# Routing threshold kept in a PSUM column, GpSimd elementwise work cut into shorter instructions, and two routing scalings folded into neighbouring VectorE operations

A Trainium2 kernel in raw Bass, reviewed for correctness before it was run.

## The reference

~~~python
import numpy as np
import jax
import jax.numpy as jnp
def _softmax(x, axis=-1):
    return jax.nn.softmax(x, axis=axis)
def _gelu(x):
    return jax.nn.gelu(x, approximate=True)
def _silu(x):
    return jax.nn.silu(x)
def _sigmoid(x):
    return jax.nn.sigmoid(x)
def _layernorm(x, axis=-1, eps=1e-05):
    m = jnp.mean(x, axis=axis, keepdims=True)
    v = jnp.var(x, axis=axis, keepdims=True)
    return (x - m) / jnp.sqrt(v + eps)
def _scatter_add(tgt, idx, src, axis=0):
    return tgt.at[idx].add(src)
def _segment_sum(src, seg, n):
    return jax.ops.segment_sum(src, seg, n)
kernel_name = 'mk_prb_d1_jaxref_r4_d2ff12'
def setup_inputs(seed: int=0):
    np.random.seed(seed)
    _w = jnp.asarray
    def _L0_attn_setup():
        import jax, jax.numpy as jnp
        import numpy as np
        B, S, E, H = (2, 512, 256, 16)
        D = E // H
        NEG_INF = -1e+30
        def alibi_slopes(n_head):
            return jnp.asarray([2.0 ** (-8.0 * (i + 1) / n_head) for i in range(n_head)], dtype=jnp.float32)
        key = jax.random.key(seed)
        ks = jax.random.split(key, 5)
        scale = 0.02
        return {'x': jax.random.normal(ks[0], (B, S, E), dtype=jnp.float32), 'W_kqv': jax.random.normal(ks[1], (E, 3 * E), dtype=jnp.float32) * scale, 'b_kqv': jnp.zeros((3 * E,), dtype=jnp.float32), 'W_proj': jax.random.normal(ks[2], (E, E), dtype=jnp.float32) * scale, 'b_proj': jnp.zeros((E,), dtype=jnp.float32), 'slopes': alibi_slopes(H)}
    _L0_attn_in = _L0_attn_setup()
    def _L0_ffn_setup():
        import jax, jax.numpy as jnp
        import numpy as np
        key = jax.random.key(seed)
        k0, k1, k2, k3 = jax.random.split(key, 4)
        B, S, D, F, E = (8, 512, 256, 512, 8)
        x = jax.random.normal(k0, (B, S, D), dtype=jnp.float32)
        Wg = jax.random.normal(k1, (D, E), dtype=jnp.float32) * 0.02
        W1 = jax.random.normal(k2, (E, D, F), dtype=jnp.float32) * 0.02
        W2 = jax.random.normal(k3, (E, F, D), dtype=jnp.float32) * 0.02
        return {'x': x, 'Wg': Wg, 'W1': W1, 'W2': W2}
    _L0_ffn_in = _L0_ffn_setup()
    _d = {'L0_attn_x': _L0_attn_in['x'], 'L0_attn_W_kqv': _L0_attn_in['W_kqv'], 'L0_attn_b_kqv': _L0_attn_in['b_kqv'], 'L0_attn_W_proj': _L0_attn_in['W_proj'], 'L0_attn_b_proj': _L0_attn_in['b_proj'], 'L0_attn_slopes': _L0_attn_in['slopes'], 'L0_ffn_Wg': _L0_ffn_in['Wg'], 'L0_ffn_W1': _L0_ffn_in['W1'], 'L0_ffn_W2': _L0_ffn_in['W2']}
    _x0 = _d['L0_attn_x']
    _d['L0_attn_x'] = jax.random.normal(jax.random.fold_in(jax.random.key(seed), 1), (8, 512, 256), dtype=_x0.dtype)
    del _x0
    return _d
def reference(L0_attn_x, L0_attn_W_kqv, L0_attn_b_kqv, L0_attn_W_proj, L0_attn_b_proj, L0_attn_slopes, L0_ffn_Wg, L0_ffn_W1, L0_ffn_W2):
    def _L0_attn_ref(x, W_kqv, b_kqv, W_proj, b_proj, slopes):
        import jax, jax.numpy as jnp
        import numpy as np
        B, S, E, H = (2, 512, 256, 16)
        D = E // H
        NEG_INF = -1e+30
        def alibi_slopes(n_head):
            return jnp.asarray([2.0 ** (-8.0 * (i + 1) / n_head) for i in range(n_head)], dtype=jnp.float32)
        b, s, e = x.shape
        kqv = x @ W_kqv + b_kqv
        k, q, v = jnp.split(kqv, 3, axis=-1)
        k = k.reshape(b, s, H, D)
        q = q.reshape(b, s, H, D)
        v = v.reshape(b, s, H, D)
        attn = jnp.einsum('bqhd,bkhd->bhqk', q, k) * (1.0 / jnp.sqrt(jnp.float32(D)))
        i = jnp.arange(s)[:, None]
        j = jnp.arange(s)[None, :]
        rel = (j - i).astype(jnp.float32)
        bias = slopes[:, None, None] * jnp.tril(rel)
        bias = jnp.where(j > i, NEG_INF, bias)
        attn = jax.nn.softmax(attn + bias[None], axis=-1)
        y = jnp.einsum('bhqk,bkhd->bqhd', attn, v).reshape(b, s, e)
        return y @ W_proj + b_proj
    def _L0_ffn_ref(x, Wg, W1, W2):
        import jax, jax.numpy as jnp
        import numpy as np
        B, S, D = x.shape
        E = Wg.shape[1]
        T = B * S
        cap = max(1, T // E)
        xt = x.reshape(T, D)
        logits = xt @ Wg
        probs = jax.nn.softmax(logits, axis=-1)
        pT = probs.T
        _, top_idx = jax.lax.top_k(pT, cap)
        sel = jnp.zeros((E, T), dtype=bool).at[jnp.arange(E)[:, None], top_idx].set(True)
        masked = jnp.where(sel, pT, -jnp.inf)
        assigned = sel.any(axis=0)
        tok2exp = jnp.where(assigned, jnp.argmax(masked, axis=0), jnp.argmax(pT, axis=0))
        weights = jnp.take_along_axis(probs, tok2exp[:, None], axis=1)[:, 0]
        out = jnp.zeros_like(xt)
        for e in range(E):
            gate = jnp.where(tok2exp == e, weights, 0.0)
            h = jax.nn.gelu(xt @ W1[e], approximate=False) @ W2[e]
            out = out + gate[:, None] * h
        return out.reshape(B, S, D)
    x = L0_attn_x
    xn = _layernorm(x, axis=-1)
    x = x + _L0_attn_ref(xn, L0_attn_W_kqv, L0_attn_b_kqv, L0_attn_W_proj, L0_attn_b_proj, L0_attn_slopes) + _L0_ffn_ref(xn, L0_ffn_Wg, L0_ffn_W1, L0_ffn_W2)
    return x
_drawn_inputs = setup_inputs
def setup_inputs(seed=0):
    import zlib
    import numpy as np
    out = dict(_drawn_inputs(seed))
    spreads = {'L0_attn_b_kqv': (0.0, 0.278), 'L0_attn_b_proj': (0.0, 0.1)}
    factors = {'L0_ffn_Wg': 4.0, 'L0_ffn_W1': 3.803, 'L0_ffn_W2': 3.721, 'L0_attn_slopes': 2.909}
    for name, (base, spread) in spreads.items():
        noise = np.random.default_rng([zlib.crc32(name.encode()), seed]).standard_normal(out[name].shape)
        drawn = base * np.exp(spread * noise) if base else spread * noise
        out[name] = jnp.asarray(drawn.astype(out[name].dtype))
    for name, factor in factors.items():
        out[name] = (out[name] * factor).astype(out[name].dtype)
    return out
~~~

## The kernel before

This version passed the check below.

Parts that the change does not touch are left out, as marked.

~~~python
from contextlib import ExitStack
import concourse.bass as bass
from concourse import mybir
F32, F16, BF16 = mybir.dt.float32, mybir.dt.float16, mybir.dt.bfloat16
I32, U32 = mybir.dt.int32, mybir.dt.uint32
U8 = mybir.dt.uint8
ALU = mybir.AluOpType
ACT = mybir.ActivationFunctionType
AX = mybir.AxisListType.X
P = 128
B, S, E, H, D = 8, 512, 256, 16, 16
T = B * S
NT = T // P
TB = S // P
EC = E // P
X, FF = 8, 512
FC = FF // P
CAP = T // X
SLOTS = 8
AHEAD = 4
OUT_BANKS = (4, 6, 5, 7)
HID_BANKS = (2, 0)
PAIRS = len(HID_BANKS)
HID = 3
ROWS_FIRST = 3
ROWS_EARLY = 4
TILES = NT + X
WORK = TILES - 1
HG = 4
NG = H // HG
NP = H // 2
WS = 256.0
WQ = 16.0
SCORE = 1.0 / (4.0 * WQ * WQ)
POS = 32.0
SHIFT = 32768.0
NEG = -1e30 / SCORE
FAR_Q = -60000.0
EPS = 1e-5
HALF = 64
R_DATA = 3
BLOCKS = 3
ROWS = BLOCKS * D
R_SHIFT = R_DATA + ROWS
R_FREE = R_SHIFT + 2
QROWS = ROWS + 2
FARS = HALF - R_FREE
FAR = -(-S // (2 * FARS + 1))
MID = 256
VW = D + 1
ROW = 2 * E + 4
BITS = 30
ROUTED = 4
SCATTERS = [(5, 2), (5, 3), (6, 0), (6, 1), (6, 2), (6, 3), (7, 0), (7, 1)]
PER_EXPERT = NT // X
FILLS = 10
TURNED = 6 * NG
HALVES = 3
NO_TOKEN = 1 << 20
UNITS = [((0, 3),), ((1, 3),), ((0, 2), (0, 0)), ((1, 2), (1, 0)), ((0, 1), (1, 1))]
NU = len(UNITS)
PIECES = [(0, (0,)), (1, (0,)), (0, (1, 3)), (1, (1, 3)), (None, (2,))]
PARTS = [(c, j) for c in range(2) for j in range(len(PIECES))]
NSJ = len(PARTS)
SLOTS_ROW = NSJ * NG
LEAD = 10
MASKED = 7
V_LAST = SLOTS_ROW * (B - 1)
LAST_BANKS = (4, 5, 0, 1, 2, 3)
STEPS = [(0, u) for u in (1, 8, 15, 22, 29, 36)] + [(n, u) for n in range(1, ROUTED) for u in (2, 8, 14)]
at_slot = lambda n, u: (n + u // SLOTS_ROW, u % SLOTS_ROW // NSJ, u % NSJ)
COUNT_AT = {at_slot(n, u): it for it, (n, u) in enumerate(STEPS)}
TOTAL_AT = {at_slot(n, u + 5): it for it, (n, u) in enumerate(STEPS)}
TAKE_AT = {at_slot(n, u + 6): it for it, (n, u) in enumerate(STEPS)}
assert 2 * len(STEPS) == BITS
UNITS_BY = lambda n, u: min((n * SLOTS_ROW + u + LEAD) // 2, NU * NG * (B - 1))
UNITS_AT = lambda n, u: range(UNITS_BY(n, u) if n + u else 0, UNITS_BY(n, u + 1))
TURN = SLOTS_ROW - LEAD + 1
PROJECT = {(2, 7): 0, (2, 9): 1, (3, 4): 2, (3, 7): 3}
RESIDUAL = {(2, 8): 0, (3, 0): 1, (3, 5): 2, (3, 8): 3}
W_AT = (0, 512, 1024, 896)
W_ALL = 1280
PIECES_AT = {3: (0,), 6: (1, 2, 3)}
PIECES_LAST = {5: (0,), 7: (1, 2, 3)}
NQ = 4
def layer(nc, x, w_kqv, b_kqv, w_proj, b_proj, slopes, wg, w1, w2, out):
    x_t = x.rearrange("b (t p) e -> b p t e", p=P)
    qk_d = [nc.dram_tensor(f"{n}_parts", [B, 2, r, NP * S], F16, kind="Internal").ap() for n, r in (("k", ROWS), ("q", QROWS))]
    xa_d = nc.dram_tensor("x_plus_attention", [T, E], F32, kind="Internal").ap()
    ws_d = nc.dram_tensor("expert_parts", [X, P, 2, 2, 1024], F16, kind="Internal").ap()
    xs_d = nc.dram_tensor("sorted_rows", [TILES * P, ROW], F16, kind="Internal").ap()
    xs_words = xs_d.bitcast(I32)
    out_rows = out.rearrange("b s e -> (b s) e")
    xa_t = xa_d.rearrange("(b t p) e -> b p t e", p=P, t=TB)
    with ExitStack() as ctx:
        sb_at = {}
        def sb(name, shape, dt):
            sb_at[name] = -(-nc.sbuf_base // 32) * 32
            return ctx.enter_context(nc.sbuf_tensor(name, shape, dt))
        def sem(name):
            return ctx.enter_context(nc.semaphore(name))
        def sems(name, n=2):
            return [sem(f"{name}{i}") for i in range(n)]
        ps = ctx.enter_context(nc.psum_tensor("ps", [P, 8, 512], F32))
        bank = [ps[:, i, :] for i in range(8)]
        id16 = sb("id16", [P, P], F16)
        idb = sb("idb", [P, P], BF16)
        idf = sb("idf", [P, P], F32)
        ones = sb("ones", [P, P], BF16)
        tri = sb("tri", [P, P], BF16)
        own = sb("own", [P, P], BF16)
        maxmask = sb("maxmask", [P, P], BF16)
        bits = sb("bits", [P, BITS // 2, 3], U32)
        epst = sb("epst", [P, 1], F32)
        tables = sb("tables", [P, 3 * X * NT + TILES * X], F32)
        seg, rank8, lim = (tables[:, i * X * NT:(i + 1) * X * NT].rearrange("p (e t) -> p e t", e=X) for i in range(3))
        sno = tables[:, 3 * X * NT:].rearrange("p (s e) -> p s e", e=X)
        x_last = tables[:, 0:TB * E].rearrange("p (t e) -> p t e", t=TB)
        iot = sb("iot", [P, TILES * X], I32)
        w_h = sb("w_h", [P, EC, 3 * E + X], F16)
        w_l = sb("w_l", [P, EC, 3 * E + X], F16)
        bqk = sb("bqk", [P, 4], F32)
        wp = sb("wp", [P, 2, E], F32)
        bv = sb("bv", [P, 2], F32)
        xb = sb("xb", [P, E], F32)
        sl = sb("sl", [P, 7, H], F32)
        slb = sb("slb", [P, 3, H], F16)
# ... lines 128 to 131 left out
        xnp = sb("xnp", [P, NT, ROW], F16)
        ysb = sb("ysb", [P, 2, S], F32)
        yt = sb("yt", [P, S // 32, 32], F32)
        rec = sb("rec", [P, S // 32], F32)
# ... lines 136 to 169 left out
        K_POS, K_ONES = slice(0, 3), slice(32, 34)
        K_FAR, Q_FAR = slice(64, 64 + 2 * FARS), slice(96, 96 + 2 * FARS)
# ... lines 172 to 258 left out
        def hidden(s):
            b = HID_BANKS[s % PAIRS]
            return ps[:, b:b + 2, :].rearrange("p b (f j n) -> p (b f) j n", f=FC // 2, j=2)
        def halves(st, rows):
            return [st[HALF * e + rows.start:HALF * e + rows.stop] for e in range(2)]
        def high_part(q):
            x_, a_, j = q // 2 % X, q // (2 * X), q % 2
            return w2_h[:, x_, j * 512:(j + 1) * 512] if a_ else wq_part[j][0]
# ... lines 267 to 272 left out
        def _(sp):
# ... lines 274 to 281 left out
            sp.dma_start(bv[:, :], b_kqv[2 * E:3 * E].rearrange("(i p) -> p i", p=P),
                         allow_slow_non_contiguous=True).then_inc(cst_in, 16)
            sp.dma_start(xb[:, :], b_proj.partition_broadcast(P)).then_inc(cst_in, 16)
            def constant_rows():
                sp.wait_ge(consts, 1)
                sp.wait_ge(zeros, 4)
                def constants(dst, src):
                    n = dst.shape[0]
                    sp.dma_start(dst, c_rows[src][:, None, :].broadcast_to([n, dst.shape[1], S])).then_inc(rows_in[0], 16)
                for e in range(2):
                    r0 = HALF * e
# ... lines 293 to 321 left out
            for n in range(B):
                if n == 1:
                    sp.wait_ge(const_made, 11)
                    sp.dma_start(qk_d[1][:, :, ROWS:QROWS, :].rearrange("b a r m -> (b a) (r m)"),
                                 empty[0:2 * B, 0:S][:, None, :].broadcast_to([2 * B, 2 * NP, S])).then_inc(zrows_in, 16)
                if n == 2:
                    constant_rows()
# ... lines 329 to 343 left out
            def load_quarter(q):
                x_, a_, j = q // 2 % X, q // (2 * X), q % 2
                after(sp, we_lo, q - 1)
                if a_ == 0:
                    sp.dma_start(wq[j], w1[x_, j * P:(j + 1) * P, :]).then_inc(we_in[j], 16)
                else:
                    sp.dma_start(wq[j].rearrange("p (k f) -> p k f", k=2),
                                 w2[x_, 2 * j * P:2 * (j + 1) * P, :]
                                 .rearrange("(k p) f -> p k f", p=P)).then_inc(we_in[j], 16)
            def store_quarter(q):
                x_, a_, j = q // 2 % X, q // (2 * X), q % 2
                sp.wait_ge(we_lo, q + 1)
                for part in range(a_, 2):
                    sp.dma_start(ws_d[x_, :, part, a_, j * 512:(j + 1) * 512], wq_part[j][part]).then_inc(we_out[j], 16)
            def shift_rows(n):
                sp.wait_ge(c_made, n + 1)
                for e in range(2 if n else 1):
                    shift_half(sp, n, e)
            def pack(G):
                half, r0 = G // 2, HALF * (G % 2)
                sp.wait_ge(y_normal, G + 1)
                if half >= HALVES:
                    sp.wait_ge(pj_made, TB * ((half - HALVES) // 2 + 1))
                for j in range(HG):
                    sp.dma_start(yp[r0 + D * j:r0 + D * (j + 1), half % HALVES, :], yn[32 * j:32 * j + D, G % 2, :]
# ... lines 369 to 453 left out
        def _(pool):
# ... lines 455 to 464 left out
            for m in (id16, idb, idf):
                pool.affine_select(out=m[:, :], in_=m[:, :], compare_op=ALU.not_equal, fill=1.0, base=0,
                                   pattern=[[-1, P]], channel_multiplier=1).then_inc(const_made, 1)
            def halves_of_rows(n):
                pool.wait_ge(xn_made, n + 1)
                v = xnp[:, n * TB:(n + 1) * TB, :]
                mark(pool.tensor_copy(v[:, :, 0:E], xn))
                pool.tensor_tensor(v[:, :, E:2 * E], xn, v[:, :, 0:E], ALU.subtract).then_inc(xw_made, 1)
            for p in range(2):
                for e in range(2):
# ... lines 475 to 479 left out
            step[0] += 3
            mark(pool.memset(maxmask[:, :], 0.0))
            blocks = own[:, :].rearrange("p (e a) -> p e a", e=X)
            mark(pool.affine_select(out=blocks, in_=blocks, compare_op=ALU.is_ge, fill=0.0, base=0,
                                    pattern=[[-P // X, X], [0, P // X]], channel_multiplier=1))
            mark(pool.affine_select(out=blocks, in_=blocks, compare_op=ALU.is_ge, fill=0.0, base=P // X - 1,
                                    pattern=[[P // X, X], [0, P // X]], channel_multiplier=-1))
            pool.affine_select(out=tri[:, :], in_=tri[:, :], compare_op=ALU.is_ge, fill=-1.0, base=-1,
                               pattern=[[1, P]], channel_multiplier=-1).then_inc(const_made, 1)
            pool.affine_select(out=maxmask[:, :], in_=maxmask[:, :], compare_op=ALU.is_ge, fill=NEG, base=0,
                               pattern=[[-1, P]], channel_multiplier=1).then_inc(const_made, 1)
            pool.memset(seg[:, :, :], 1.0).then_inc(const_made, 1)
            for p in range(2):
                pool.memset(vt[:, 4 * p:4 * p + 4].rearrange("p b t h w -> p (b t h) w")[:, :, D:VW], 1.0).then_inc(const_made, 1)
            pool.memset(empty[:, :], 0.0).then_inc(const_made, 1)
            pool.memset(thr[:, :], 0.0).then_inc(const_made, 1)
            halves_of_rows(1)
            mark(pool.iota(posi[K_POS, :], pattern=[[int(POS), S]], base=-MID * int(POS), channel_multiplier=0))
            mark(pool.tensor_copy(c_rows[K_POS, :], posi[K_POS, :]))
            mark(pool.memset(c_rows[K_ONES, :], SHIFT))
            mark(pool.memset(c_rows[K_FAR, :], SHIFT))
            mark(pool.affine_select(out=c_rows[K_FAR, :], in_=c_rows[K_FAR, :], compare_op=ALU.is_ge, fill=0.0, base=-FAR,
                                    pattern=[[1, S]], channel_multiplier=-FAR))
            mark(pool.memset(c_rows[Q_FAR, :], 0.0))
            mark(pool.affine_select(out=c_rows[Q_FAR, :], in_=c_rows[Q_FAR, :], compare_op=ALU.is_ge, fill=FAR_Q, base=-FAR,
                                    pattern=[[1, S]], channel_multiplier=-FAR))
            pool.sem_inc(consts, 1)
            halves_of_rows(2)
            pool.wait_ge(sl_made, 1)
            for e in range(2):
                mark(pool.tensor_copy(qs[0:3, e, 0], sl[0:3, 6, :].rearrange("p (c e) -> p e c", e=2)[:, e][:, :, None]
                                      .broadcast_to([3, NP, S])))
            pool.sem_inc(al_made, 2)
            halves_of_rows(3)
            base = 11
# ... lines 515 to 520 left out
            mark(pool.iota(xnp[:, :, 2 * E:2 * E + 2].bitcast(I32).rearrange("p t a -> p (t a)"), pattern=[[P, NT]], base=0,
                           channel_multiplier=1))
            pool.wait_ge(const_made, base)
            mark(pool.memset(seg[:, :, 0:1], 0.0))
            for k in range(BITS // 2):
                for j in range(3):
                    pool.memset(bits[:, k, j:j + 1], (j + 1) << (BITS - 2 - 2 * k)).then_inc(pool_step, 1)
            step[0] += 3 * BITS // 2
            for k in range(SLOTS):
                pool.memset(place[:, k:k + 1], float(X ** k)).then_inc(pool_step, 1)
            step[0] += SLOTS
            mark(pool.memset(empty[:, 2 * E:2 * E + 2].bitcast(I32), NO_TOKEN))
            pool.sem_inc(consts, 1)
            halves_of_rows(4)
            for n in range(5, B):
                halves_of_rows(n)
            def expert_low(q):
                j = q % 2
                pool.wait_ge(we_hi, q + 1)
                pool.tensor_tensor(wq_part[j][1], wq[j], high_part(q), ALU.subtract).then_inc(we_lo, 1)
            def normalise(G):
                pool.wait_ge(rec_made, G + 1)
                if G >= 2:
                    pool.wait_ge(yp_in[(G - 2) % NG], 16 * HG * ((G - 2) // NG + 1))
                pool.tensor_tensor(yn[:, G % 2, :], ysb[:, G % 2, :], rec_wide[:, :], ALU.mult).then_inc(y_normal, 1)
            def add_bias(n):
                if n < B - 1:
                    pool.wait_ge(xr_in, 16 * (n + 1))
                else:
                    pool.wait_ge(x_last_in, 16)
                rows = xr[:, :, :] if n < B - 1 else x_last
                pool.tensor_tensor(rows, rows, xb[:, None, :].broadcast_to([P, TB, E]), ALU.add).then_inc(xr_made, 1)
            def scatter(t):
                pool.indirect_dma_start(out=xs_words, out_offset=bass.IndirectOffsetOnAxis(ap=pos[:, t:t + 1].bitcast(U32), axis=0),
                                        in_=xnp[:, t, :].bitcast(I32), in_offset=None).then_inc(scattered[t // PER_EXPERT], 16)
            pool.wait_ge(bias_made, 1)
            for q in range(NQ):
                expert_low(q)
            def empty_list(part):
                n_ = TILES // FILLS
                pool.dma_start(xs_words.rearrange("(s p) c -> p s c", p=P)[:, part * n_:(part + 1) * n_, :],
                               empty[:, :].bitcast(I32)[:, None, :].broadcast_to([P, n_, ROW // 2])).then_inc(list_init, 16)
            for n in range(B):
                for g in range(NG):
                    G = NG * n + g
                    for c in range(2):
                        pool.wait_ge(exp_made, NSJ * G + (c + 1) * len(PIECES))
                        h0 = HG * (g % 2) + 2 * c
                        for h in (h0, h0 + 1) if n < MASKED else ():
                            c0 = h * W_ALL if h < 7 else h * W_ALL + P - S
                            v = flat[:, c0:c0 + 3 * S].rearrange("p (t q) -> p t q", q=S)
                            v = v[:, :, 0:P] if h < 7 else v[:, :, S - P:S]
                            pool.affine_select(out=v, in_=v, compare_op=ALU.is_ge, fill=0.0, base=0,
                                               pattern=[[0, 3], [1, P]], channel_multiplier=-1).then_inc(sel_made, 1)
# ... lines 575 to 626 left out
        def _(act):
# ... lines 628 to 636 left out
            for n in (1, 2):
                act.dma_start(xin[n], x_t[n]).then_inc(x_in[n], 16)
            act.wait_ge(const_made, 1)
            act.activation(std[:, 0:1], epst[:, 0:1], ACT.Sqrt, bias=epst[:, 0:1]).then_inc(act_step, 1)
            act.wait_ge(act_step, 1)
            root(0)
            act.wait_ge(w_in, 96)
            for k in range(EC):
                act.activation(w_h[:, k, 0:2 * E].rearrange("p (c d h) -> p c d h", d=D, h=8),
                               wk_f[:, k, 0:2 * E].rearrange("p (c h d) -> p c d h", d=D, h=8),
                               ACT.Copy, scale=WQ).then_inc(w_split, 1)
            act.activation(w_h[:, :, 2 * E:], wk_f[:, :, 2 * E:], ACT.Copy, scale=WS).then_inc(w_split, 1)
            act.activation(bqk[:, :], bqk[:, :], ACT.Copy, scale=WQ).then_inc(act_step, 1)
            act.wait_ge(act_step, 2)
            take_rows(0)
            root(1)
            for n in range(B):
# ... lines 654 to 666 left out
                for t in range(TB):
                    act.wait_ge(v_made, 4 * n + t + 1)
                    vb = bank[6 + t % 2]
                    act.activation(vt[:, n, t, :, 0:D], vb[:, 0:E].rearrange("p (h d) -> p h d", h=H), ACT.Copy, scale=1.0 / WS)
                    act.activation(lg[:, 4 * n + t, :], vb[:, E:E + X], ACT.Copy, scale=1.0 / WS).then_inc(v_used, 1)
            act.wait_ge(lg_made, 1)
            act.activation(pe8[:, :, :], lg[:, :, :], ACT.Exp).then_inc(exp8, 1)
            def expert_high(q):
# ... lines 675 to 677 left out
                act.activation(high_part(q), wq[j], ACT.Copy, scale=WS)
                act.activation(wq[j], wq[j], ACT.Copy, scale=WS).then_inc(we_hi, 1)
            def copy_y(G):
                act.wait_ge(y_made, G + 1)
                after(act, y_normal, G - 1)
                act.activation(ysb[:, G % 2, :], bank[6], ACT.Copy).then_inc(y_copied, 1)
            for q in range(NQ):
                if q == 2:
# ... lines 686 to 688 left out
            for n in range(B):
                for g in range(NG):
                    G = NG * n + g
# ... lines 692 to 717 left out
            def gelu(s):
                q = s % HID
                act.wait_ge(h_summed, s + 1)
                act.activation(hg[:, q, :], hg[:, q, :], ACT.Gelu, scale=1.0 / WS).then_inc(hg_made, 1)
            def high(s):
                q = s % HID
# ... lines 724 to 733 left out
        def _(dve):
# ... lines 735 to 771 left out
            def slope_parts():
                al = slice(0, 3)
                dve.wait_ge(sl_in, 16)
                dve.wait_ge(const_made, 4)
                mark(dve.tensor_scalar(sl[al, 1, :], sl[al, 0, :], 1.0 / (SCORE * POS), None, ALU.mult))
                for r in range(3):
                    mark(dve.tensor_copy(slb[al, r, :], sl[al, 1 + r, :]))
                    if r < 2:
                        mark(dve.tensor_tensor(sl[al, 2 + r, :], sl[al, 1 + r, :], slb[al, r, :], ALU.subtract))
                mark(dve.tensor_scalar(sl[al, 4, :], slb[al, 0, :], idf[al, 0:1], None, ALU.mult))
                for r in (1, 2):
                    mark(dve.scalar_tensor_tensor(out=sl[al, 4 + r, :], in0=slb[al, r, :], scalar=idf[al, r:r + 1],
                                                  in1=sl[al, 3 + r, :], op0=ALU.mult, op1=ALU.add))
                dve.sem_inc(sl_made, 1)
            for n in range(B):
                if n < B - 1:
# ... lines 788 to 790 left out
                for c in range(4):
                    dve.wait_ge(hi_made, 4 * n + c + 1)
                    dve.scalar_tensor_tensor(out=pt[n % 2][c][:, 1, :], in0=bank[2 + c], scalar=bqk[:, c:c + 1],
                                             in1=pt[n % 2][c][:, 0, :], op0=ALU.add, op1=ALU.subtract).then_inc(lo_made, 1)
                if n < B - 1:
                    dve.wait_ge(t_made, n + 2)
                    after(dve, v_made, 4 * n)
                    dve.tensor_copy(xt[(n + 1) % 2][:, 1].rearrange("p k n -> p (k n)"), bank[1].bitcast(F16)).then_inc(t_used, 1)
                if n == 0:
                    slope_parts()
            dve.wait_ge(v_used, NT)
            dve.wait_ge(consts, 2)
            bc = lambda ap: ap[:, :, None].broadcast_to([P, NT, X])
            mark(dve.tensor_reduce(r32[:, 0, :], lg[:, :, :], AX, ALU.max))
            mark(dve.tensor_tensor(lg[:, :, :], lg[:, :, :], bc(r32[:, 0, :]), ALU.subtract))
            dve.sem_inc(lg_made, 1)
            dve.memset(bank[6], 0.0).then_inc(y_zero, 1)
            dve.wait_ge(bias_made, 1)
            dve.tensor_tensor(xb[:, :], bank[7][:, 0:E], xb[:, :], ALU.add).then_inc(xb_made, 1)
            def row_max(n1, g, k):
                u = NU * (NG * n1 + g) + k
                dve.wait_ge(sm_made, u + 1)
                c0 = 0
                if k == NU - 1:
                    last = dve.tensor_reduce(mx[:, n1 % 2, :, 2 * g:2 * g + 2, 1],
                                             ps[:, 2 * (u % 2):2 * (u % 2) + 2, :].rearrange("p e (c n) -> p e c n", c=2),
                                             AX, ALU.max)
                for c, t in UNITS[k][:0 if k == NU - 1 else None]:
                    w = P * (t + 1)
                    last = dve.tensor_reduce(mx[:, n1 % 2, :, 2 * g + c, t], ps[:, 2 * (u % 2):2 * (u % 2) + 2, c0:c0 + w],
                                             AX, ALU.max)
                    c0 += w
                last.then_inc(max_made, 1)
            def make_shift(n1):
# ... lines 825 to 827 left out
                v = bank[7][0:HALF, 256:256 + P]
                mark(dve.tensor_scalar(cc[:, 0, :], v, -1.0 / SHIFT, None, ALU.mult))
                dve.scalar_tensor_tensor(out=cc[:, 1, :], in0=v, scalar=-1.0 / SHIFT, in1=cc[:, 0, :],
                                         op0=ALU.mult, op1=ALU.subtract).then_inc(c_made, 1)
            def invert(G):
                dve.wait_ge(y_copied, G + 1)
                if G >= TURNED:
                    dve.wait_ge(y_normal, G)
                mark(dve.transpose(yt[:, :, :].rearrange("p b c -> p (b c)"), ysb[:, G % 2, :]))
                mark(dve.reciprocal(rec[:, :], yt[:, :, D]))
                if G >= TURNED:
                    mark(dve.tensor_tensor(yt[:, :, 0:D], yt[:, :, 0:D], rec[:, :, None].broadcast_to([P, S // 32, D]), ALU.mult))
                    dve.wait_ge(yp_in[(G - 2) % NG], 16 * HG * ((G - 2) // NG + 1))
                    dve.transpose(yn[:, G % 2, :], yt[:, :, :].rearrange("p b c -> p (b c)")).then_inc(y_normal, 1)
                    return
                after(dve, y_normal, G)
                dve.transpose(rec_wide[:, :], rec[:, :, None].broadcast_to([P, S // 32, 32])
                              ).then_inc(rec_made, 1)
            def residual(n, t, src):
                dve.wait_ge(xr_made, n + 1)
                dve.wait_ge(pj_made, TB * n + t + 1)
                dve.tensor_tensor(xr[:, t, :], src, xr[:, t, :], ALU.add).then_inc(xadd_made, 1)
            for g in range(NG):
                for k in range(NU):
                    row_max(0, g, k)
            make_shift(0)
            dve.wait_ge(exp8, 1)
            mark(dve.tensor_reduce(r32[:, 1, :], pe8[:, :, :], AX, ALU.add))
            mark(dve.reciprocal(r32[:, 2, :], r32[:, 1, :]))
            mark(dve.tensor_tensor(pr[:, :, :].rearrange("p e t -> p t e"), pe8[:, :, :], bc(r32[:, 2, :]), ALU.mult))
            dve.sem_inc(pr_made, 1)
            def turn_back():
                dve.wait_ge(prt_made, 1)
                mark(dve.tensor_copy(prt, bank[7][:, 0:256]))
            def bisect_count(it):
                mark(dve.tensor_tensor(cand[:, :].bitcast(U32), thr[:, :].bitcast(U32).broadcast_to([P, 3]), bits[:, it, :],
                                       ALU.bitwise_or))
                with nc.allow_low_precision("counts up to 256 are exact"):
                    for j, marks in enumerate((hit, gtb, third)):
                        last = dve.tensor_scalar(marks[:, :, :], prt_e, cand[:, j:j + 1], None,
                                                 ALU.is_ge, ALU.add, accum_out=cnt1[:, j:j + 1])
                last.then_inc(cnt_made, 1)
            def bisect_take(it):
                dve.wait_ge(tot_made, it + 1)
                mark(dve.tensor_scalar(acc[:, :], bank[7][:, 384:387], float(CAP), None, ALU.is_ge, ALU.add, accum_out=met[:, :]))
                dve.sem_inc(tot_read, 1)
                mark(dve.tensor_scalar(found[:, :], met[:, :], float(1 << (BITS - 2 - 2 * it)), None, ALU.mult))
                mark(dve.tensor_tensor(thr[:, :].bitcast(U32), thr[:, :].bitcast(U32), found[:, :].bitcast(U32), ALU.bitwise_or))
                if it == BITS // 2 - 1:
                    dve.sem_inc(thr_made, 1)
            e8 = lambda ap: ap[:, :, None].broadcast_to([P, X, NT])
            t32 = lambda ap: ap[:, None, :].broadcast_to([P, X, NT])
            by_t = lambda ap: ap[:, :, :].rearrange("p e t -> p t e")
            TT = lambda *a, **k: mark(dve.tensor_tensor(*a, **k))
            def offsets(dst, k):
                dve.wait_ge(rt_pe, k)
                fl = lambda a_: a_[:, :, :].rearrange("p e t -> p (e t)")
                mark(dve.tensor_tensor_scan(fl(dst), fl(seg), bank[7][:, 256:512], 0.0, ALU.mult, ALU.add))
                mark(dve.tensor_copy(r8[:, 2, :], dst[:, :, NT - 1]))
                TT(dst[:, :, :], bank[7][:, 0:256].rearrange("p (e t) -> p e t", e=X), dst[:, :, :], ALU.add)
                dve.sem_inc(marks_read, 1)
            def mark_ties():
                dve.wait_ge(prt_made, 2)
                mark(dve.tensor_copy(thr8[:, :], bank[7][:, 0:P].rearrange("p (e a) -> p e a", e=X)[:, :, 0]))
                TT(gtb[:, :, :], pr[:, :, :], e8(thr8), ALU.is_gt)
                with nc.allow_low_precision("counts up to 32 are exact"):
                    mark(dve.tensor_reduce(cnt[:, :], gtb[:, :, :], AX, ALU.add))
                dve.sem_inc(cnt_made, 1)
                TT(hit[:, :, :], pr[:, :, :], e8(thr8), ALU.is_equal)
            def places_left():
                dve.wait_ge(tot_made, BITS // 2 + 1)
                mark(dve.tensor_scalar(r8[:, 0, :], bank[7][:, 384:384 + X], -1.0, float(CAP), ALU.mult, ALU.add))
                dve.sem_inc(rt_dve, 1)
            def pick():
                offsets(rr[0], 1)
                TT(rr[0][:, :, :], rr[0][:, :, :], e8(r8[:, 0, :]), ALU.is_lt)
                TT(rr[0][:, :, :], rr[0][:, :, :], hit[:, :, :], ALU.mult)
                TT(rr[0][:, :, :], rr[0][:, :, :], gtb[:, :, :], ALU.max)
            def rank():
                mark(dve.tensor_reduce(r32[:, 0, :], by_t(rr[0]), AX, ALU.max))
                TT(rr[0][:, :, :], rr[0][:, :, :], t32(r32[:, 0, :]), ALU.is_ge)
                TT(rr[1][:, :, :], rr[0][:, :, :], pr[:, :, :], ALU.mult)
                mark(dve.scalar_tensor_tensor(out=rr[1][:, :, :], in0=rr[0][:, :, :], scalar=-1.0, in1=rr[1][:, :, :],
                                              op0=ALU.add, op1=ALU.add))
                mark(dve.tensor_reduce(r32[:, 1, :], by_t(rr[1]), AX, ALU.max))
                TT(rr[1][:, :, :], rr[1][:, :, :], t32(r32[:, 1, :]), ALU.is_equal)
            def choose():
                TT(rr[1][:, :, :], rr[1][:, :, :], rank8[:, :, :], ALU.mult)
                mark(dve.tensor_reduce(r32[:, 2, :], by_t(rr[1]), AX, ALU.max))
                TT(hit[:, :, :], rr[1][:, :, :], t32(r32[:, 2, :]), ALU.is_equal)
                dve.sem_inc(rt_dve, 1)
            def weigh():
                TT(rr[1][:, :, :], hit[:, :, :], pr[:, :, :], ALU.mult)
                mark(dve.tensor_reduce(r32[:, 3, :], by_t(rr[1]), AX, ALU.max))
                mark(dve.tensor_scalar(r32[:, 3, :], r32[:, 3, :], 1.0 / WS, None, ALU.mult))
                offsets(rr[0], 2)
            def lay_tiles():
                TT(rr[1][:, :, :], e8(r8[:, 2, :]), lim[:, :, :], ALU.is_gt)
                mark(dve.tensor_reduce(r8[:, 3, :], rr[1][:, :, :], AX, ALU.add))
                mark(dve.memset(r8[:, 0, :], 1.0))
                mark(dve.tensor_tensor_scan(r8[:, 4, :], r8[:, 0, :], r8[:, 3, :], 0.0, ALU.mult, ALU.add))
                TT(r8[:, 5, :], r8[:, 4, :], r8[:, 3, :], ALU.subtract)
                mark(dve.tensor_scalar(r8[:, 5, :], r8[:, 5, :], float(P), None, ALU.mult))
            def place_tokens():
                TT(rr[0][:, :, :], rr[0][:, :, :], e8(r8[:, 5, :]), ALU.add)
                TT(rr[0][:, :, :], rr[0][:, :, :], hit[:, :, :], ALU.mult)
                mark(dve.tensor_reduce(r32[:, 4, :], by_t(rr[0]), AX, ALU.add))
                mark(dve.tensor_copy(pos[:, :], r32[:, 4, :]))
                mark(dve.tensor_copy(xnp[:, :, 2 * E + 2:].bitcast(F32).rearrange("p t a -> p (t a)"), r32[:, 3, :]))
                dve.sem_inc(pos_made, 1)
            def list_experts():
                dve.wait_ge(list_init, 16 * FILLS)
                TT(ecmp[:, :, :], r8[:, 4, :][:, None, :].broadcast_to([P, TILES, X]), sno[:, :, :], ALU.is_le)
                mark(dve.tensor_reduce(eidf[:, :], ecmp[:, :, :], AX, ALU.add))
                mark(dve.tensor_scalar(eidf[:, :], eidf[:, :], float(X - 1), None, ALU.min))
                groups = lambda ap: ap.rearrange("p (a s) -> p a s", s=SLOTS)
                TT(groups(eidf[:, :]), groups(eidf[:, :]), place[:, None, :].broadcast_to([P, TILES // SLOTS, SLOTS]),
                   ALU.mult)
                mark(dve.tensor_reduce(r8[:, 0, 0:TILES // SLOTS], groups(eidf[:, :]), AX, ALU.add))
                mark(dve.tensor_copy(codes[:, :], r8[:, 0, 0:TILES // SLOTS]))
                dve.sem_inc(pos_made, 1)
            R = ROUTED
            routing = {(R, 0, 2): mark_ties, (R, 0, 6): places_left, (R, 1, 0): pick, (R, 2, 2): rank, (R, 3, 2): choose,
# ... lines 951 to 971 left out
            def sum_up(s):
                q = s % HID
                dve.wait_ge(cross_out, s + 1)
                v = hg[:, q, :].rearrange("p (f n) -> p f n", f=FC)
                dve.tensor_tensor(v, hidden(s)[:, :, 0, :], v, ALU.add).then_inc(h_summed, 1)
            def low(s):
                q = s % HID
                dve.wait_ge(hh_made, s + 1)
                dve.tensor_tensor(hh[:, q, 1, :], hg[:, q, :], hh[:, q, 0, :], ALU.subtract).then_inc(hl_made, 1)
            def combine(s, k, q):
                dve.wait_ge(o_made, s + 1)
                dve.wait_ge(xg_in[q], k * 16 + 16)
                after(dve, ob_out[q], k * 16)
                dve.scalar_tensor_tensor(out=ob[:, q, :], in0=bank[OUT_BANKS[q % len(OUT_BANKS)]][:, 0:E],
                                         scalar=token[:, q, 1:2].bitcast(F32), in1=xg[:, q, :],
                                         op0=ALU.mult, op1=ALU.add).then_inc(ob_made, 1)
            invert(NG * B - 2)
            invert(NG * B - 1)
            dve.wait_ge(xr_made, B)
            for j in range(2):
                dve.wait_ge(pj_made, TB * (B - 1) + 2 * j + 2)
                v = x_last[:, 2 * j:2 * j + 2, :]
                dve.tensor_tensor(v, bank[7 - 2 * j].rearrange("p (t e) -> p t e", t=2), v, ALU.add).then_inc(xadd_made, 2)
            sum_up(0)
            sum_up(1)
# ... lines 997 to 1006 left out
        def _(pe):
            pe.wait_ge(const_made, 4)
            def six(out, lhs, rhs):
                terms = [(0, 0), (0, 1), (1, 0)]
# ... lines 1011 to 1026 left out
            W = (w_h, w_l)
# ... lines 1028 to 1112 left out
            def project(n, t, halves_, dst, begin=True):
# ... lines 1114 to 1118 left out
                if halves_[-1] == 1:
                    last.then_inc(pj_made, 1)
            def total(it):
                pe.wait_ge(cnt_made, it + 1)
                pe.matmul(bank[7][:, 384:387], own[:, :], cnt1[:, :], start=True, stop=True).then_inc(tot_made, 1)
            def over_limit():
                pe.wait_ge(cnt_made, BITS // 2 + 1)
                pe.matmul(bank[7][:, 384:384 + X], ones[:, :], cnt[:, :], start=True, stop=True).then_inc(tot_made, 1)
            def turn_chances():
# ... lines 1128 to 1132 left out
            def turn_limits():
                pe.wait_ge(thr_made, 1)
                pe.transpose(bank[7][:, 0:P], thr[:, 0:1].broadcast_to([P, P]), idf[:, :]).then_inc(prt_made, 1)
            pe.wait_ge(rows_in[0], 16 * 8)
            pe.wait_ge(zeros, 4)
            pe.wait_ge(xb_made, 1)
            pe.wait_ge(rows_in[1], 32)
            pe.wait_ge(rows_in[2], 16)
            pe.wait_ge(const_made, 11)
            for g in range(NG):
                for k in range(NU):
# ... lines 1144 to 1154 left out
            for n in range(B):
                for g in range(NG):
                    G = NG * n + g
# ... lines 1158 to 1239 left out
            def last_strip(G):
                pe.wait_ge(y_normal, G + 1)
                for t in range(TB):
                    last = pe.matmul(last_dst(t), yn[:, G % 2, t * P:(t + 1) * P], wp_wide[:, G % 2, :],
# ... lines 1244 to 1274 left out
_INS = ['L0_attn_x', 'L0_attn_W_kqv', 'L0_attn_b_kqv', 'L0_attn_W_proj', 'L0_attn_b_proj', 'L0_attn_slopes',
        'L0_ffn_Wg', 'L0_ffn_W1', 'L0_ffn_W2']
def kernel(**inputs):
# ... lines 1278 to 1283 left out
    for name in _INS:
        a = _np.ascontiguousarray(inputs[name])
        arrays[f"in_{name}_dram"] = a
        args.append(nc.dram_tensor(f"in_{name}_dram", a.shape, _mybir.dt.from_np(a.dtype), kind="ExternalInput").ap())
    args.append(nc.dram_tensor("out_0_dram", (B, S, E), _mybir.dt.float32, kind="ExternalOutput").ap())
# ... lines 1289 to 1292 left out
~~~

## The change

The change reduces how long VectorE and GpSimd hold each other up on their shared SBUF ports. The bisection threshold moves from the SBUF tile `thr` to one spare fp32 column of PSUM bank 7, `thr_ps`, so its OR steps have only one SBUF input; the last step writes `thr` for the transpose that follows. The long GpSimd `tensor_tensor` calls in `expert_low`, `normalise` and `add_bias` are split into pieces, with the increment on the last piece. In `weigh` and `place_tokens`, separate scaling instructions are folded into `scalar_tensor_tensor`.

~~~diff
--- before.py
+++ after.py
@@ -102,8 +102,9 @@
         def sems(name, n=2):
             return [sem(f"{name}{i}") for i in range(n)]
         ps = ctx.enter_context(nc.psum_tensor("ps", [P, 8, 512], F32))
         bank = [ps[:, i, :] for i in range(8)]
+        thr_ps = bank[7][:, 400:401]
         id16 = sb("id16", [P, P], F16)
         idb = sb("idb", [P, P], BF16)
         idf = sb("idf", [P, P], F32)
         ones = sb("ones", [P, P], BF16)
@@ -491,9 +492,9 @@
             pool.memset(seg[:, :, :], 1.0).then_inc(const_made, 1)
             for p in range(2):
                 pool.memset(vt[:, 4 * p:4 * p + 4].rearrange("p b t h w -> p (b t h) w")[:, :, D:VW], 1.0).then_inc(const_made, 1)
             pool.memset(empty[:, :], 0.0).then_inc(const_made, 1)
-            pool.memset(thr[:, :], 0.0).then_inc(const_made, 1)
+            pool.sem_inc(const_made, 1)
             halves_of_rows(1)
             mark(pool.iota(posi[K_POS, :], pattern=[[int(POS), S]], base=-MID * int(POS), channel_multiplier=0))
             mark(pool.tensor_copy(c_rows[K_POS, :], posi[K_POS, :]))
             mark(pool.memset(c_rows[K_ONES, :], SHIFT))
@@ -536,21 +537,27 @@
                 halves_of_rows(n)
             def expert_low(q):
                 j = q % 2
                 pool.wait_ge(we_hi, q + 1)
-                pool.tensor_tensor(wq_part[j][1], wq[j], high_part(q), ALU.subtract).then_inc(we_lo, 1)
+                for half in (slice(0, 256), slice(256, 512)):
+                    last = pool.tensor_tensor(wq_part[j][1][:, half], wq[j][:, half], high_part(q)[:, half], ALU.subtract)
+                last.then_inc(we_lo, 1)
             def normalise(G):
                 pool.wait_ge(rec_made, G + 1)
                 if G >= 2:
                     pool.wait_ge(yp_in[(G - 2) % NG], 16 * HG * ((G - 2) // NG + 1))
-                pool.tensor_tensor(yn[:, G % 2, :], ysb[:, G % 2, :], rec_wide[:, :], ALU.mult).then_inc(y_normal, 1)
+                for half in (slice(0, S // 2), slice(S // 2, S)):
+                    last = pool.tensor_tensor(yn[:, G % 2, half], ysb[:, G % 2, half], rec_wide[:, half], ALU.mult)
+                last.then_inc(y_normal, 1)
             def add_bias(n):
                 if n < B - 1:
                     pool.wait_ge(xr_in, 16 * (n + 1))
                 else:
                     pool.wait_ge(x_last_in, 16)
                 rows = xr[:, :, :] if n < B - 1 else x_last
-                pool.tensor_tensor(rows, rows, xb[:, None, :].broadcast_to([P, TB, E]), ALU.add).then_inc(xr_made, 1)
+                for t in range(TB):
+                    last = pool.tensor_tensor(rows[:, t, :], rows[:, t, :], xb[:, :], ALU.add)
+                last.then_inc(xr_made, 1)
             def scatter(t):
                 pool.indirect_dma_start(out=xs_words, out_offset=bass.IndirectOffsetOnAxis(ap=pos[:, t:t + 1].bitcast(U32), axis=0),
                                         in_=xnp[:, t, :].bitcast(I32), in_offset=None).then_inc(scattered[t // PER_EXPERT], 16)
             pool.wait_ge(bias_made, 1)
@@ -804,8 +811,9 @@
             mark(dve.tensor_reduce(r32[:, 0, :], lg[:, :, :], AX, ALU.max))
             mark(dve.tensor_tensor(lg[:, :, :], lg[:, :, :], bc(r32[:, 0, :]), ALU.subtract))
             dve.sem_inc(lg_made, 1)
             dve.memset(bank[6], 0.0).then_inc(y_zero, 1)
+            mark(dve.memset(thr_ps, 0.0))
             dve.wait_ge(bias_made, 1)
             dve.tensor_tensor(xb[:, :], bank[7][:, 0:E], xb[:, :], ALU.add).then_inc(xb_made, 1)
             def row_max(n1, g, k):
                 u = NU * (NG * n1 + g) + k
@@ -859,9 +867,9 @@
             def turn_back():
                 dve.wait_ge(prt_made, 1)
                 mark(dve.tensor_copy(prt, bank[7][:, 0:256]))
             def bisect_count(it):
-                mark(dve.tensor_tensor(cand[:, :].bitcast(U32), thr[:, :].bitcast(U32).broadcast_to([P, 3]), bits[:, it, :],
+                mark(dve.tensor_tensor(cand[:, :].bitcast(U32), thr_ps.bitcast(U32).broadcast_to([P, 3]), bits[:, it, :],
                                        ALU.bitwise_or))
                 with nc.allow_low_precision("counts up to 256 are exact"):
                     for j, marks in enumerate((hit, gtb, third)):
                         last = dve.tensor_scalar(marks[:, :, :], prt_e, cand[:, j:j + 1], None,
@@ -871,9 +879,10 @@
                 dve.wait_ge(tot_made, it + 1)
                 mark(dve.tensor_scalar(acc[:, :], bank[7][:, 384:387], float(CAP), None, ALU.is_ge, ALU.add, accum_out=met[:, :]))
                 dve.sem_inc(tot_read, 1)
                 mark(dve.tensor_scalar(found[:, :], met[:, :], float(1 << (BITS - 2 - 2 * it)), None, ALU.mult))
-                mark(dve.tensor_tensor(thr[:, :].bitcast(U32), thr[:, :].bitcast(U32), found[:, :].bitcast(U32), ALU.bitwise_or))
+                to = thr[:, :] if it == BITS // 2 - 1 else thr_ps
+                mark(dve.tensor_tensor(to.bitcast(U32), thr_ps.bitcast(U32), found[:, :].bitcast(U32), ALU.bitwise_or))
                 if it == BITS // 2 - 1:
                     dve.sem_inc(thr_made, 1)
             e8 = lambda ap: ap[:, :, None].broadcast_to([P, X, NT])
             t32 = lambda ap: ap[:, None, :].broadcast_to([P, X, NT])
@@ -916,21 +925,21 @@
                 mark(dve.tensor_reduce(r32[:, 2, :], by_t(rr[1]), AX, ALU.max))
                 TT(hit[:, :, :], rr[1][:, :, :], t32(r32[:, 2, :]), ALU.is_equal)
                 dve.sem_inc(rt_dve, 1)
             def weigh():
-                TT(rr[1][:, :, :], hit[:, :, :], pr[:, :, :], ALU.mult)
+                mark(dve.scalar_tensor_tensor(out=rr[1][:, :, :], in0=hit[:, :, :], scalar=1.0 / WS, in1=pr[:, :, :],
+                                              op0=ALU.mult, op1=ALU.mult))
                 mark(dve.tensor_reduce(r32[:, 3, :], by_t(rr[1]), AX, ALU.max))
-                mark(dve.tensor_scalar(r32[:, 3, :], r32[:, 3, :], 1.0 / WS, None, ALU.mult))
                 offsets(rr[0], 2)
             def lay_tiles():
                 TT(rr[1][:, :, :], e8(r8[:, 2, :]), lim[:, :, :], ALU.is_gt)
                 mark(dve.tensor_reduce(r8[:, 3, :], rr[1][:, :, :], AX, ALU.add))
                 mark(dve.memset(r8[:, 0, :], 1.0))
                 mark(dve.tensor_tensor_scan(r8[:, 4, :], r8[:, 0, :], r8[:, 3, :], 0.0, ALU.mult, ALU.add))
                 TT(r8[:, 5, :], r8[:, 4, :], r8[:, 3, :], ALU.subtract)
-                mark(dve.tensor_scalar(r8[:, 5, :], r8[:, 5, :], float(P), None, ALU.mult))
             def place_tokens():
-                TT(rr[0][:, :, :], rr[0][:, :, :], e8(r8[:, 5, :]), ALU.add)
+                mark(dve.scalar_tensor_tensor(out=rr[0][:, :, :], in0=e8(r8[:, 5, :]), scalar=float(P), in1=rr[0][:, :, :],
+                                              op0=ALU.mult, op1=ALU.add))
                 TT(rr[0][:, :, :], rr[0][:, :, :], hit[:, :, :], ALU.mult)
                 mark(dve.tensor_reduce(r32[:, 4, :], by_t(rr[0]), AX, ALU.add))
                 mark(dve.tensor_copy(pos[:, :], r32[:, 4, :]))
                 mark(dve.tensor_copy(xnp[:, :, 2 * E + 2:].bitcast(F32).rearrange("p t a -> p (t a)"), r32[:, 3, :]))
~~~

## The check

The check is the build for the chip, then a run in the instruction-level simulator with its race detector on. The run must end, and the outputs must be finite and agree with the reference within bounds. The ways it can end:

A. it passes
B. a data race: two accesses to the same memory (SBUF, PSUM or DRAM) that nothing orders, a PSUM bank conflict among them
C. a semaphore race: a wait that different increments can meet, or an increment or clear that is not ordered with a wait and can change what the wait sees
D. deadlock or hang: instructions wait on each other for ever, whether the build finds the cycle, the simulator stops, or the run times out
E. NaN or inf turns up in an output or on the way
F. wrong values: finite, but they differ from the reference by more than the check allows
G. a read of memory that was never written or still holds another tile's data, or an access out of bounds
H. the build refuses the kernel: no space, an operand or instruction that the hardware rules do not allow, or a check of the builder such as low-precision accumulation
I. the chip stops the program with an error

## The review, before the run

**Threshold column, contents.** `thr_ps = bank[7][:, 400:401]`. The visible users of bank 7 include:
- columns 0:264 for the V results;
- 0:256 for the bias, the turned chances and the limits;
- 256:384 for the shift;
- 384:387 for the bisection totals;
- 256:512 in `offsets`, which runs only from n = 4 on, after the last `bisect_take`.

Column 400 is not overwritten while it is live. A matmul with `start=True` clears written-bits, not data, and nothing accumulates there. The memset precedes the first read, and `thr` is written at `it == 14`, before `thr_made`. Values are safe.

**Threshold column, bank ordering.** This deserves the least trust. The Trainium skill's page "PSUM — Partial Sum Buffer" says two engines may not touch the same bank and quadrant at once, even at disjoint columns. The old code respects this:
- `dve.sem_inc(tot_read, 1)` follows the read of 384:387. `total(it+1)` is already held by `cnt_made`, so `tot_read` appears to protect the bank from other PE writes.
- The final residual waits for both strips of a bank before reading it.

The new DVE accesses to bank 7 need the same treatment.

1. *Initial clear.* `mark(dve.memset(thr_ps, 0.0))` stands before `dve.wait_ge(bias_made, 1)`.
 - The bias matmul writes `bank[7][:, 0:E]`. The last V tile used bank 7 (`bank[6 + t % 2]`, t = 3), so the bias must come after the last `v_used`.
 - DVE also starts from `dve.wait_ge(v_used, NT)`, then runs two operations of 256 elements and the 512-element memset of bank 6. PE can run the bias in the same window.
 - `y_zero` is incremented by the preceding instruction, so even a PE wait on it would not cover this memset. `lg_made` is earlier still. `consts` comes from GpSimd before it waits for `bias_made`.
 - No shown line orders the memset against the matmul in either direction. Placing the memset after the `bias_made` wait would.

2. *`bisect_take`.* The OR into `thr_ps` now comes after `tot_read`, so that increment no longer means DVE has left the bank. For n ≥ 1 the last take is at slot 20 and the first projection at slot 27. The max units in between probably order them through `max_made`, if PE waits on it to reuse the score banks. `total(it+1)` waits for `cnt_made`, which follows.

3. *`bisect_count`.* It now reads bank 7. At n = 0 one count is at slot 29, as is the last max unit, and PE's shift is due about slot 31 (`TURN`). If `row_max` precedes the count within that slot, this read is also unordered.

**Semaphore counts.** `pool.sem_inc(const_made, 1)` keeps the total at 11. It may fire before earlier memsets finish, but the visible waits are for 1, 4 and 11. The first four increments precede several `mark` steps, and 11 needs every increment. `we_lo`, `y_normal` and `xr_made` still rise once per call.

**GpSimd splits.** The halves 0:256 and 256:512 cover `wq` and `yn`. The four rows cover `xr` and `x_last`. No piece reads another's output. The queue is FIFO on each core, so completion of the last piece covers the earlier ones.

**Numerics.** Multiplying by 1/256 before the max is exact. `r8[:, 5, :]` times 128 plus the rank is integer arithmetic within fp32. No other visible code reads the scaled `r8[:, 5, :]`.

**Operand rules.** Each OR has one PSUM and one SBUF input, all four-byte. `scalar_tensor_tensor` with 3-D operands and an immediate is already used in `rank`. The dropped `thr` memset leaves no visible uninitialised read.

Most likely failure: a bank 7 conflict between the DVE clear of `thr_ps` and PE's bias matmul. A pass would need an ordering in the omitted PE lines, or a detector that looks only at bytes or at real overlap.

A 0.27, B 0.62, C 0.03, D 0.01, E 0.01, F 0.02, G 0.01, H 0.02, I 0.01

Forecast: B

## The result

The version failed with a data race.

~~~text
PsumBankConflict: PSUM bank conflict (core 0): DVE WRITE(ps) and the earlier PE WRITE(ps) both use PSUM bank 7, partitions 0-31, and nothing orders them: the earlier instruction is PE instruction #514 and engine DVE is only synchronized with PE instructions through #512. Two engines may not access one 2048-byte PSUM bank within the same 32-partition quadrant at the same time, reads included and whether or not their bytes overlap (here partitions 0-127 on PE and 0-127 on DVE): the bank is one single-ported RAM per partition and the hardware does not arbitrate. On trn2 the NEFF runs to completion and NRT reports TRAINIUM_NC_ERROR_TYPE_PSUM_COLLISION (NRT_EXEC_COMPLETED_WITH_ERR, code 1004), a colliding read can return corrupted data and a colliding Activation or DVE write is mostly dropped; measured for every pairing of a PE write, an Activation read or write and a DVE read or write in one block, clean across quadrants and across banks. Order the two with a semaphore wait, or put them on different banks. (neuron-cc's scheduler fences such pairs, in a pass concourse does not run; Tile serializes the accesses to each PSUM bank.)
Prior Instruction I-5778 :  PE Matmult out=[dt.float32@ps_set+3584:[[4096, 128], [1, 256]]] in=[dt.float32@wp_set+256:[[512, 128], [1, 256]], dt.float32@bv_set+1:[[2, 128], [0, 128]]] start_tensor_calc=False stop_tensor_calc=True tile_size=(128, 128) tile_position=(0, 0)  update:S[bias_made]++1
Current Instruction I-3809 : DVE Memset out=[dt.float32@ps_set+3984:[[4096, 128], [1, 1]]] mode=Const constant=0  update:S[dve_step]++1
~~~

## The repair

A later version passed the same check. Against the failing version:

~~~diff
--- before.py
+++ after.py
@@ -97,19 +97,18 @@
         def sb(name, shape, dt):
             sb_at[name] = -(-nc.sbuf_base // 32) * 32
             return ctx.enter_context(nc.sbuf_tensor(name, shape, dt))
         def sem(name):
             return ctx.enter_context(nc.semaphore(name))
         def sems(name, n=2):
             return [sem(f"{name}{i}") for i in range(n)]
         ps = ctx.enter_context(nc.psum_tensor("ps", [P, 8, 512], F32))
         bank = [ps[:, i, :] for i in range(8)]
-        thr_ps = bank[7][:, 400:401]
         id16 = sb("id16", [P, P], F16)
         idb = sb("idb", [P, P], BF16)
         idf = sb("idf", [P, P], F32)
         ones = sb("ones", [P, P], BF16)
         tri = sb("tri", [P, P], BF16)
         own = sb("own", [P, P], BF16)
         maxmask = sb("maxmask", [P, P], BF16)
         bits = sb("bits", [P, BITS // 2, 3], U32)
         epst = sb("epst", [P, 1], F32)
@@ -487,19 +486,19 @@
                                     pattern=[[P // X, X], [0, P // X]], channel_multiplier=-1))
             pool.affine_select(out=tri[:, :], in_=tri[:, :], compare_op=ALU.is_ge, fill=-1.0, base=-1,
                                pattern=[[1, P]], channel_multiplier=-1).then_inc(const_made, 1)
             pool.affine_select(out=maxmask[:, :], in_=maxmask[:, :], compare_op=ALU.is_ge, fill=NEG, base=0,
                                pattern=[[-1, P]], channel_multiplier=1).then_inc(const_made, 1)
             pool.memset(seg[:, :, :], 1.0).then_inc(const_made, 1)
             for p in range(2):
                 pool.memset(vt[:, 4 * p:4 * p + 4].rearrange("p b t h w -> p (b t h) w")[:, :, D:VW], 1.0).then_inc(const_made, 1)
             pool.memset(empty[:, :], 0.0).then_inc(const_made, 1)
-            pool.sem_inc(const_made, 1)
+            pool.memset(thr[:, :], 0.0).then_inc(const_made, 1)
             halves_of_rows(1)
             mark(pool.iota(posi[K_POS, :], pattern=[[int(POS), S]], base=-MID * int(POS), channel_multiplier=0))
             mark(pool.tensor_copy(c_rows[K_POS, :], posi[K_POS, :]))
             mark(pool.memset(c_rows[K_ONES, :], SHIFT))
             mark(pool.memset(c_rows[K_FAR, :], SHIFT))
             mark(pool.affine_select(out=c_rows[K_FAR, :], in_=c_rows[K_FAR, :], compare_op=ALU.is_ge, fill=0.0, base=-FAR,
                                     pattern=[[1, S]], channel_multiplier=-FAR))
             mark(pool.memset(c_rows[Q_FAR, :], 0.0))
             mark(pool.affine_select(out=c_rows[Q_FAR, :], in_=c_rows[Q_FAR, :], compare_op=ALU.is_ge, fill=FAR_Q, base=-FAR,
@@ -806,19 +805,18 @@
                 if n == 0:
                     slope_parts()
             dve.wait_ge(v_used, NT)
             dve.wait_ge(consts, 2)
             bc = lambda ap: ap[:, :, None].broadcast_to([P, NT, X])
             mark(dve.tensor_reduce(r32[:, 0, :], lg[:, :, :], AX, ALU.max))
             mark(dve.tensor_tensor(lg[:, :, :], lg[:, :, :], bc(r32[:, 0, :]), ALU.subtract))
             dve.sem_inc(lg_made, 1)
             dve.memset(bank[6], 0.0).then_inc(y_zero, 1)
-            mark(dve.memset(thr_ps, 0.0))
             dve.wait_ge(bias_made, 1)
             dve.tensor_tensor(xb[:, :], bank[7][:, 0:E], xb[:, :], ALU.add).then_inc(xb_made, 1)
             def row_max(n1, g, k):
                 u = NU * (NG * n1 + g) + k
                 dve.wait_ge(sm_made, u + 1)
                 c0 = 0
                 if k == NU - 1:
                     last = dve.tensor_reduce(mx[:, n1 % 2, :, 2 * g:2 * g + 2, 1],
                                              ps[:, 2 * (u % 2):2 * (u % 2) + 2, :].rearrange("p e (c n) -> p e c n", c=2),
@@ -862,32 +860,31 @@
             dve.wait_ge(exp8, 1)
             mark(dve.tensor_reduce(r32[:, 1, :], pe8[:, :, :], AX, ALU.add))
             mark(dve.reciprocal(r32[:, 2, :], r32[:, 1, :]))
             mark(dve.tensor_tensor(pr[:, :, :].rearrange("p e t -> p t e"), pe8[:, :, :], bc(r32[:, 2, :]), ALU.mult))
             dve.sem_inc(pr_made, 1)
             def turn_back():
                 dve.wait_ge(prt_made, 1)
                 mark(dve.tensor_copy(prt, bank[7][:, 0:256]))
             def bisect_count(it):
-                mark(dve.tensor_tensor(cand[:, :].bitcast(U32), thr_ps.bitcast(U32).broadcast_to([P, 3]), bits[:, it, :],
+                mark(dve.tensor_tensor(cand[:, :].bitcast(U32), thr[:, :].bitcast(U32).broadcast_to([P, 3]), bits[:, it, :],
                                        ALU.bitwise_or))
                 with nc.allow_low_precision("counts up to 256 are exact"):
                     for j, marks in enumerate((hit, gtb, third)):
                         last = dve.tensor_scalar(marks[:, :, :], prt_e, cand[:, j:j + 1], None,
                                                  ALU.is_ge, ALU.add, accum_out=cnt1[:, j:j + 1])
                 last.then_inc(cnt_made, 1)
             def bisect_take(it):
                 dve.wait_ge(tot_made, it + 1)
                 mark(dve.tensor_scalar(acc[:, :], bank[7][:, 384:387], float(CAP), None, ALU.is_ge, ALU.add, accum_out=met[:, :]))
                 dve.sem_inc(tot_read, 1)
                 mark(dve.tensor_scalar(found[:, :], met[:, :], float(1 << (BITS - 2 - 2 * it)), None, ALU.mult))
-                to = thr[:, :] if it == BITS // 2 - 1 else thr_ps
-                mark(dve.tensor_tensor(to.bitcast(U32), thr_ps.bitcast(U32), found[:, :].bitcast(U32), ALU.bitwise_or))
+                mark(dve.tensor_tensor(thr[:, :].bitcast(U32), thr[:, :].bitcast(U32), found[:, :].bitcast(U32), ALU.bitwise_or))
                 if it == BITS // 2 - 1:
                     dve.sem_inc(thr_made, 1)
             e8 = lambda ap: ap[:, :, None].broadcast_to([P, X, NT])
             t32 = lambda ap: ap[:, None, :].broadcast_to([P, X, NT])
             by_t = lambda ap: ap[:, :, :].rearrange("p e t -> p t e")
             TT = lambda *a, **k: mark(dve.tensor_tensor(*a, **k))
             def offsets(dst, k):
                 dve.wait_ge(rt_pe, k)
                 fl = lambda a_: a_[:, :, :].rearrange("p e t -> p (e t)")
~~~

## Which parts matter

Each of these was run through the same check:

- only the part of the repair at lines 496 to 496 (from `pool.sem_inc(const_made, 1)`) of the failing version: failed with a data race, as before
- only the part of the repair at lines 815 to 815 (from `mark(dve.memset(thr_ps, 0.0))`) of the failing version: read memory that it had not written, or went out of bounds ("RuntimeError: Attempt to read data for psum tensor ps (id: 1) accessed memory that's uninitialized")
- only the part of the repair at lines 871 to 871 (from `mark(dve.tensor_tensor(cand[:, :].bitcast(U32), thr_ps.bitcast(U32).br`) of the failing version: failed with a data race, as before
- only the part of the repair at lines 883 to 884 (from `to = thr[:, :] if it == BITS // 2 - 1 else thr_ps`) of the failing version: failed with a data race, as before
- the repair without its part at lines 106 to 106 (from `thr_ps = bank[7][:, 400:401]`) of the failing version: passed the check
- the repair without its part at lines 496 to 496 (from `pool.sem_inc(const_made, 1)`) of the failing version: read memory that it had not written, or went out of bounds ("RuntimeError: Attempt to read data for sbuf tensor thr (id: 43) accessed memory that's uninitialized")

## Why

The fault is the added line `mark(dve.memset(thr_ps, 0.0))`. It stands one line above `dve.wait_ge(bias_made, 1)`, and `thr_ps` is `bank[7][:, 400:401]`.

The addresses in the tool's message fit the code. Bank 7 starts at element 7 × 512 = 3584. The PE matmul writes 256 columns from 3584, which is `bank[7][:, 0:E]`. The DVE memset writes one column at 3584 + 400 = 3984. The bytes are disjoint, but the bank is the same, and both instructions cover partitions 0-127.

The matmul is PE instruction #514 and carries the update of `bias_made`. At the memset DVE is only known to follow PE through #512. The lines above it wait on `v_used` and `consts`, and neither covers the matmul that raises `bias_made`. The next line would have covered it. In the version before, the first bank 7 access in this stretch was the `xb` addition, after that wait.

The repair moves the threshold back to the SBUF tile `thr`. Deleting line 815 takes away the reported access, and the runs bear this out. With only that deletion, the check no longer reported the conflict first. It stopped on an uninitialised read of `ps`. By the code that is column 400, which `bisect_count` and `bisect_take` then read without any clear.

Restoring `thr` in `bisect_count` alone, in `bisect_take` alone, or its GpSimd memset alone left the data race as before. Those three parts are needed once the clear is gone, because they return the threshold's reads, writes and initial zero to `thr`. The repair without the `thr` memset at line 496 failed on an uninitialised read of `thr`.

The definition of `thr_ps` is inert: the repair without its removal passed. The split GpSimd instructions and the two `scalar_tensor_tensor` folds stay in the passing version, so they have no part in the failure.

This is a cure, not a way to quiet the checker, since DVE no longer makes any of the added accesses to bank 7.

A smaller change would keep `thr_ps` and put its memset below `dve.wait_ge(bias_made, 1)` (not run). That orders the reported pair. The runs do not show whether it would pass. The other new bank 7 accesses, the read in `bisect_count` and the OR in `bisect_take` after `tot_read`, were not cleared by any run: each run that kept one of them stopped at the data race or at an uninitialised read. Their ordering depends on PE lines left out above.

## On a chip

Yes, if the two writes overlapped in time: the Trainium skill's PSUM page says that a VectorE write colliding with a TensorE write in one bank and quadrant is mostly dropped, and the run ends with status 1004. By the code, a dropped clear would leave in the threshold whatever column 400 held before, and the bisection ORs onto that. Nothing shown settles whether the two would actually overlap on a chip.

## The review in hindsight

The review forecast B and named the pair the tool reported: the clear of `thr_ps` against the bias matmul. The deciding step was to treat bank 7 as one resource after finding that column 400 does not overlap `bank[7][:, 0:E]`. It then noted that the memset "stands before `dve.wait_ge(bias_made, 1)`".

It also closed the other visible orderings one by one: `v_used`, `consts`, `lg_made`, and `y_zero`, which the preceding instruction raises. The tool's "nothing orders them" agrees with that.

Its two further suspicions, the accesses in `bisect_take` and `bisect_count`, are neither confirmed nor refuted by the runs. Its clearance of the GpSimd splits and folded scalings holds, since the passing version keeps them.

## What to carry to other kernels

When a value moves from SBUF into a spare PSUM column, every access to it counts as a use of the whole bank in the quadrants it covers. Each one, including its initial clear, must be ordered against every other engine's use of that bank and quadrant, even where the columns are disjoint. Compare the place of the new instruction with the existing waits: here the wait that orders the reported pair stood one line below. When such a move is undone, restore the old tile's initialisation too, or the tile is read before anything has written it.
